# A change to a kernel

A Trainium2 kernel in Tile for eight cores. Each change is traced through the code before it is run; then its result is given, and at the end why.

## The inputs

The reference program's inputs, by name, type and shape, before any split over the cores:

~~~text
x: bfloat16 [32, 512, 64]
adj: bfloat16 [512, 512]
L0_gnn_weight_self: bfloat16 [64, 64]
L0_gnn_weight_neighbor: bfloat16 [64, 64]
L0_gnn_bias: bfloat16 [64]
L1_gnn_net_params: bfloat16 [8192]
L2_gnn_W: bfloat16 [64, 64]
L2_gnn_a: bfloat16 [128]
L3_gnn_Wh: bfloat16 [8, 64, 128]
L3_gnn_bh: bfloat16 [8, 128]
L3_gnn_W_out: bfloat16 [1024, 64]
L3_gnn_b_out: bfloat16 [64]
~~~

## The kernel

This version passes the check below.

~~~python
from concourse import mybir, bass
from concourse.masks import make_identity
F32 = mybir.dt.float32
BF = mybir.dt.bfloat16
F16 = mybir.dt.float16
AF = mybir.ActivationFunctionType
ALU = mybir.AluOpType
AX = mybir.AxisListType
P = 128
T = 4
N = 512
F = 64
H = 8
D = 128
NB = 4
BIG2 = -9000000000000000.0
BIG3 = -1e16
def input_shard_spec():
    return {"x": (("core_a", "core_b", "hbm"), None, None)}
def kernel(tc, ins, outs):
    nc = tc.nc
    V, S, G, PE = nc.vector, nc.scalar, nc.gpsimd, nc.tensor
    out = outs[0]
    with (
        tc.sbuf_pool(name="const", bufs=1) as cp,
        tc.sbuf_pool(name="state", bufs=1) as sp,
        tc.sbuf_pool(name="work", bufs=2) as wp,
        tc.sbuf_pool(name="small", bufs=4) as mp,
        tc.psum_pool(name="ps_s", bufs=4) as ps_s,
        tc.psum_pool(name="ps_a", bufs=2) as ps_a,
        tc.psum_pool(name="ps_o", bufs=1) as ps_o,
        tc.psum_pool(name="ps_h", bufs=1) as ps_h,
    ):
        S.preload_act_table_set("natural_log_exp_and_others")
        xin = cp.tile([P, NB, T, F], BF, name="xin")
        nc.sync.dma_start(out=xin[:], in_=ins["x"][:, :, :].rearrange("b (p t) f -> p b t f", t=T))
        adjn = wp.tile([P, T, N], BF, name="pts", bufs=4)
        nc.sync.dma_start(out=adjn[:], in_=ins["adj"][:, :].rearrange("(p t) m -> p t m", t=T))
        idf = cp.tile([P, P], F32, name="idf")
        make_identity(nc, idf[:])
        idb = cp.tile([P, P], BF, name="idb")
        G.tensor_copy(idb[:], idf[:])
        idh = cp.tile([P, P], F16, name="idh")
        G.tensor_copy(idh[:], idf[:])
        bWs = cp.tile([P, 2, F], BF, name="bWs")
        bWn = cp.tile([P, 2, F], BF, name="bWn")
        bW1 = cp.tile([P, 2, 2, F], BF, name="bW1")
        V.memset(bWs[:], 0.0)
        V.memset(bWn[:], 0.0)
        V.memset(bW1[:], 0.0)
        npv = ins["L1_gnn_net_params"][:].rearrange("(l f g) -> f l g", l=2, f=F)
        WhP = cp.tile([P, H // 2, D], BF, name="WhP")
        WhZ = cp.tile([P, H // 2, 2, D], BF, name="WhZ")
        G.memset(WhZ[:], 0.0)
        wv = ins["L3_gnn_Wh"][:, :, :].rearrange("(i two) c d -> two c i d", two=2)
        b0 = cp.tile([P, 2, F], BF, name="b0")
        V.memset(b0[:], 0.0)
        b0v = ins["L0_gnn_bias"][:].rearrange("(o f) -> o f", o=1)
        for h in range(2):
            sl = slice(h * F, (h + 1) * F)
            nc.sync.dma_start(out=bWs[sl, h, :], in_=ins["L0_gnn_weight_self"][:, :])
            nc.sync.dma_start(out=bWn[sl, h, :], in_=ins["L0_gnn_weight_neighbor"][:, :])
            nc.sync.dma_start(out=b0[0:1, h, :], in_=b0v)
        for h in range(2):
            nc.sync.dma_start(out=bW1[h * F:(h + 1) * F, :, h, :], in_=npv)
        W2d = cp.tile([F, 2, F], BF, name="W2d")
        for h in range(2):
            nc.sync.dma_start(out=W2d[:, h, :], in_=ins["L2_gnn_W"][:, :])
        a2 = cp.tile([F, 2], BF, name="a2")
        with nc.allow_non_contiguous_dma("small"):
            nc.sync.dma_start(out=a2[:], in_=ins["L2_gnn_a"][:].rearrange("(k f) -> f k", k=2))
        for h in range(2):
            nc.sync.dma_start(out=WhP[h * F:(h + 1) * F, :, :], in_=wv[h])
            nc.sync.dma_start(out=WhZ[h * F:(h + 1) * F, :, h, :], in_=wv[h])
        bhn = cp.tile([H, D], BF, name="bhn")
        nc.sync.dma_start(out=bhn[:], in_=ins["L3_gnn_bh"][:, :])
        Wout = cp.tile([P, H, F], BF, name="Wout")
        nc.sync.dma_start(out=Wout[:], in_=ins["L3_gnn_W_out"][:, :].rearrange("(h d) f -> d h f", h=H))
        bout = cp.tile([P, F], BF, name="bout")
        nc.sync.dma_start(out=bout[:], in_=ins["L3_gnn_b_out"][:].rearrange("(o f) -> o f", o=1).to_broadcast([P, F]))
        dum = cp.tile([P, 2 * P], BF, name="dum")
        V.memset(dum[:], 0.0)
        ones = cp.tile([P, P], BF, name="ones")
        V.memset(ones[:], 0.0)
        V.memset(ones[0:1, :], 1.0)
        eps = cp.tile([P, 1], F32, name="eps")
        V.memset(eps[:], 1e-5)
        adjv = adjn[:].rearrange("p t (q j) -> p t j q", j=T)
        adjT = cp.tile([P, T, N], BF, name="adjT")
        def transpose_adj():
            for j in range(T):
                pt = ps_s.tile([P, 2 * N], BF, name="pq")
                for t in range(T):
                    PE.transpose(pt[:, t * P:(t + 1) * P], adjv[:, t, j, :], idb[:])
                S.copy(adjT[:, j, :], pt[:, 0:N])
            for t in range(T):
                G.tensor_copy(adjp[:, t, :].rearrange("p (j q) -> p j q", j=T), adjv[:, t])
        adjp = cp.tile([P, T, N], BF, name="adjp")
        mask3 = wp.tile([P, T, N], F16, name="p", bufs=3)
        mask3b = cp.tile([P, T, N], BF, name="mask3b")
        adjm = cp.tile([P, T, N], BF, name="adjm")
        mb2 = cp.tile([P, T, N], BF, name="mb2")
        nid = cp.tile([P, P], BF, name="nid")
        W2T = cp.tile([P, 2, F], BF, name="W2T")
        wa1 = cp.tile([P, 2, N], F16, name="wa1")
        wa2 = cp.tile([P, 2, P], F16, name="wa2")
        bhT = cp.tile([P, H], F32, name="bhT")
        crow = cp.tile([P, T, F], BF, name="crow")
        M = cp.tile([P, H // 2, F], BF, name="M")
        A = cp.tile([P, H // 2, P], BF, name="A")
        G.memset(A[:], 0.0)
        G.memset(W2T[:], 0.0)
        G.memset(wa1[:], 0.0)
        G.memset(wa2[:], 0.0)
        rhs = [[cp.tile([P, 8, N], F16, name="rhs%d%d" % (k, e)) for e in range(2)] for k in range(2)]
        Z = [[cp.tile([P, N], BF, name="z%d%d" % (k, e)) for e in range(2)] for k in range(2)]
        def warm(n):
            ph = ps_h.tile([P, T, F], F32, name="ph")
            for _ in range(n):
                PE.matmul(ph[:].rearrange("p t f -> p (t f)"), dum[:, 0:P], dum[:], start=True, stop=True)
        def masks():
            V.tensor_scalar(mask3[:], adjp[:], 0.0, None, ALU.is_equal)
            V.tensor_scalar(nid[:], idf[:], BIG3, None, ALU.mult)
            for k in range(2):
                for e in range(2):
                    dst = slice(F, P) if e == 0 else slice(0, F)
                    rv = rhs[k][e][dst, :, :].rearrange("p (t o) n -> p t o n", o=2)
                    for o in range(2):
                        nc.sync.dma_start(out=rv[:, :, o, :], in_=mask3[o * F:(o + 1) * F, :, :])
                    lo = F if e == 0 else 0
                    G.tensor_copy(Z[k][e][dst, :].rearrange("p (k n) -> p k n", n=F),
                                  nid[dst, lo:lo + F].unsqueeze(1).to_broadcast([F, 8, F]))
            V.tensor_scalar(mb2[:], adjp[:], 0.0, BIG2, ALU.is_le, ALU.mult)
            V.tensor_scalar(mask3b[:], adjp[:], 0.0, None, ALU.is_equal)
        def setup_l2():
            pt = ps_s.tile([P, 2 * N], BF, name="pq")
            PE.transpose(pt[:, 0:F], W2d[:].rearrange("o k f -> o (k f)"), idb[0:F, 0:F])
            S.copy(W2T[0:F, 0, :], pt[0:F, 0:F])
            S.copy(W2T[F:P, 1, :], pt[F:P, 0:F])
            pa = ps_s.tile([P, N], F32, name="pq")
            PE.matmul(pa[:, 0:2], W2d[:].rearrange("o k f -> o (k f)"), a2[:], start=True, stop=True)
            wac = mp.tile([P, 2], F32, name="wac", bufs=1)
            S.copy(wac[:], pa[:, 0:2])
            for b in range(2):
                sl = slice(b * F, (b + 1) * F)
                G.tensor_copy(wa2[sl, b, :], wac[sl, 1:2].to_broadcast([F, P]))
                G.tensor_copy(wa1[sl, b, :], wac[sl, 0:1].to_broadcast([F, N]))
        bhb = cp.tile([P, H], BF, name="bhb")
        wt = cp.tile([P, N], BF, name="wt")
        def setup_l3():
            pt = ps_a.tile([P, 2 * N], BF, name="pa")
            PE.transpose(pt[:, 0:H], bhn[:], idb[0:H, 0:H])
            S.copy(bhb[:], pt[:, 0:H])
            S.activation(bhT[:], pt[:, 0:H], AF.Copy, scale=0.99)
            yield
            pt = ps_a.tile([P, 2 * N], BF, name="pa")
            for i in range(H // 2):
                PE.transpose(pt[:, i * P:(i + 1) * P], WhP[:, i, :], idb[:])
            S.copy(wt[:], pt[:, 0:N])
            yield
            pa = ps_a.tile([P, N], F32, name="pa")
            for h in range(H):
                PE.matmul(pa[0:1, 0:F], bhb[:, h:h + 1], Wout[:, h, :], start=(h == 0), stop=(h == H - 1))
            G.memset(crow[:], 0.0)
            S.activation(crow[0:1], pa[0:1, 0:F].unsqueeze(1).to_broadcast([1, T, F]), AF.Copy, scale=0.01)
            yield
            pa = ps_a.tile([P, N], F32, name="pa")
            for h in range(H):
                w = wt[:, h * F:(h + 1) * F]
                PE.matmul(pa[0:F, h * F:(h + 1) * F], w, w, start=True, stop=True)
            S.copy(A[0:F].rearrange("c i d -> c (i d)"), pa[0:F, :])
            yield
            pa = ps_a.tile([P, N], F32, name="pa")
            for h in range(H):
                PE.matmul(pa[(h % 2) * F:(h % 2 + 1) * F, (h // 2) * F:(h // 2 + 1) * F], wt[:, h * F:(h + 1) * F],
                          Wout[:, h, :], start=True, stop=True)
            S.activation(M[:].rearrange("p i f -> p (i f)"), pa[:, 0:H // 2 * F], AF.Copy, scale=0.01)
            yield
        def ln_stats(xv, nb):
            st = mp.tile([P, nb * T, 6], F32, name="ln_s")
            mv = mp.tile([P, nb, T, 2], F32, name="ln_m")
            for b in range(nb):
                for t in range(T):
                    V.bn_stats(st[:, b * T + t, :], xv[:, b, t, :])
            for b in range(nb):
                for t in range(T):
                    V.bn_aggr(mv[:, b, t, :], st[:, b * T + t, :])
            return mv
        def ln_rstd(mv, nb):
            lv = mp.tile([P, nb, T], F32, name="ln_l")
            S.activation(lv[:], mv[:, :, :, 1], AF.Ln, bias=eps[:])
            r = mp.tile([P, nb, T], F32, name="ln_r")
            S.activation(r[:], lv[:], AF.Exp, scale=-0.5)
            return r
        def ln_center(xv, mv, E):
            c = wp.tile([P, T, F], F32, name="ln_c")
            E.tensor_tensor(c[:], xv, mv[:, :, 0:1].to_broadcast([P, T, F]), ALU.subtract)
            return c
        def ln_apply(c, r, hv):
            V.scalar_tensor_tensor(hv, c[:], 0.0, r.unsqueeze(2).to_broadcast([P, T, F]), ALU.max, ALU.mult)
        def layernorm(xv, hv):
            mv = ln_stats(xv, 2)
            c = [ln_center(xv[:, b], mv[:, b], (V, G)[b]) for b in range(2)]
            r = ln_rstd(mv, 2)
            for b in range(2):
                ln_apply(c[b], r[:, b], hv[:, :, b, :])
        def transpose_pair(src, dst, idn, dt):
            pt = ps_a.tile([P, 2 * N], dt, name="pa")
            for t in range(T):
                PE.transpose(pt[:, t * P:(t + 1) * P], src[:, t, :], idn[:])
            S.copy(dst[:], pt[:, 0:N])
        def normalise(u, dst):
            V.tensor_tensor(dst, u.po[:, :, 0:F], u.r[:].unsqueeze(2).to_broadcast([P, T, F]), ALU.mult)
        def adj_mul(h):
            pa = ps_a.tile([P, N], F32, name="pa")
            for j in range(T):
                PE.matmul(pa[:], h[:, j, :], adjT[:, j, :], start=(j == 0), stop=(j == T - 1))
            return pa
        xs = [[sp.tile([P, 2, T, F], F32, name="x%d_%d" % (i, k)) for i in (1, 2, 3)] for k in range(2)]
        st = {}
        def flat(v):
            return v.rearrange("p b f -> p (b f)")
        def prologue(k):
            xv = xin[:, 2 * k:2 * k + 2]
            x1, x2, x3 = xs[k]
            h = wp.tile([P, T, 2, F], F16, name="h")
            layernorm(xv, h)
            yield
            pa = adj_mul(h[:].rearrange("p t b f -> p t (b f)"))
            ts = wp.tile([P, N], F16, name="ts")
            S.copy(ts[:], pa[:])
            hT = wp.tile([P, N], F16, name="hT")
            transpose_pair(h[:].rearrange("p t b f -> p t (b f)"), hT, idh, F16)
            po = ps_s.tile([P, T, 2, F], F32, name="pq")
            for t in range(T):
                o, tl = flat(po[:, t]), slice(t * P, (t + 1) * P)
                PE.matmul(o, ones[:], flat(b0[:]), start=True, stop=False)
                PE.matmul(o, ts[:, tl], flat(bWn[:]), start=False, stop=False)
                PE.matmul(o, hT[:, tl], flat(bWs[:]), start=False, stop=True)
            yield
            V.tensor_tensor(x1[:], xv, po[:].rearrange("p t b f -> p b t f"), ALU.add)
            h = wp.tile([P, T, 2, F], F16, name="h")
            layernorm(x1, h)
            yield
            pa = adj_mul(h[:].rearrange("p t b f -> p t (b f)"))
            ts = wp.tile([P, N], F16, name="ts")
            S.copy(ts[:], pa[:])
            po = ps_s.tile([P, T, 2, F], F32, name="pq")
            for t in range(T):
                PE.matmul(flat(po[:, t]), ts[:, t * P:(t + 1) * P], flat(bW1[:, 0]), start=True, stop=True)
            z = wp.tile([P, T, P], BF, name="z")
            S.activation(z[:], po[:].rearrange("p t b f -> p t (b f)"), AF.Relu)
            yield
            pa = adj_mul(z)
            tz = wp.tile([P, N], BF, name="tz")
            S.copy(tz[:], pa[:])
            po = ps_s.tile([P, T, 2, F], F32, name="pq")
            for t in range(T):
                PE.matmul(flat(po[:, t]), tz[:, t * P:(t + 1) * P], flat(bW1[:, 1]), start=True, stop=True)
            yield
            for b in range(2):
                V.scalar_tensor_tensor(x2[:, b], po[:, :, b, :], 0.0, x1[:, b], ALU.max, ALU.add)
            h = wp.tile([P, T, 2, F], F16, name="h")
            layernorm(x2, h)
            yield
            hT = wp.tile([P, N], F16, name="hT2")
            transpose_pair(h[:].rearrange("p t b f -> p t (b f)"), hT, idh, F16)
            po = ps_s.tile([P, T, 2, F], F32, name="pq")
            for t in range(T):
                PE.matmul(flat(po[:, t]), hT[:, t * P:(t + 1) * P], flat(W2T[:]), start=True, stop=True)
            wh = wp.tile([P, 2, T, F + 1], F16, name="wh")
            G.memset(wh[:, :, :, F:F + 1], 1.0)
            S.copy(wh[:, :, :, 0:F].rearrange("p b t f -> p t b f"), po[:])
            st[k] = (hT, wh)
            yield
        tasks = {}
        def add(slot, fn, prio=3):
            tasks.setdefault(slot, []).append((prio, fn))
        taken = set()
        used = set()
        def free(g):
            while g in used:
                g += 1
            used.add(g)
            return g
        def window(g):
            while taken & {g, g + 1, g + 2}:
                g += 1
            taken.update((g, g + 1, g + 2))
            return g
        def add_back(u, g, rv, done, short=False):
            g = window(g)
            def av(ts):
                if 0 in ts:
                    u.po = ps_o.tile([P, T, F + 1], F32, name="po")
                for t in ts:
                    for j in range(T):
                        PE.matmul(u.po[:, t, :], u.pts[:, t * T + j, :], rv()[:, j, :], start=(j == 0), stop=(j == T - 1))
            def rec():
                u.r = mp.tile([P, T], F32, name="rec")
                V.reciprocal(u.r[:], u.po[:, :, F])
            if short:
                add(g, lambda: av(range(T)), 0)
                add(g + 1, rec, 0)
                add(g + 1, done, 2)
                return g
            add(g, lambda: av((0, 1)), 0)
            add(g + 1, lambda: av((2, 3)), 0)
            add(g + 2, rec, 0)
            add(g + 3, done, -1)
            return g
        def add_transpose(u, g, dma, lag=9, last=False):
            if dma:
                def go():
                    u.pts = wp.tile([P, T * T, P], F16, name="pts", bufs=4)
                    nc.sync.dma_start_transpose(out=u.pts[:], in_=u.p[:].rearrange("p t m -> p (t m)"))
                add(g, go, 2)
                return g + lag
            def half(v):
                if v == 0:
                    u.pts = wp.tile([P, T * T, P], F16, name="pts", bufs=4)
                pt = ps_s.tile([P, 2 * N], F16, name="pq")
                for c in range(8):
                    t, j = 2 * v + c // T, c % T
                    PE.transpose(pt[:, c * P:(c + 1) * P], u.p[:, t, j * P:(j + 1) * P], idh[:])
                u.pt = pt
                if last:
                    evac(v)
            def evac(v):
                pt = u.pt
                dv = u.pts[:, 8 * v:8 * v + 8, :].rearrange("p c n -> p (c n)")
                if v and last:
                    S.copy(dv[:, 0:N], pt[:, 0:N])
                    V.tensor_copy(dv[:, N:], pt[:, N:])
                elif v:
                    S.copy(dv, pt[:])
                else:
                    V.tensor_copy(dv, pt[:])
            if last:
                add(g, lambda: half(0))
                add(g + 2, lambda: half(1))
                return g + 3
            for v in range(2):
                add(g + 2 * v, lambda v=v: half(v))
                add(g + 2 * v, lambda v=v: evac(v))
            return g + 3
        class Obj:
            pass
        def soft(u, t):
            if t == 0:
                u.p = wp.tile([P, T, N], F16, name="p", bufs=3)
            pq = u.pq[t]
            sc = wp.tile([P, N], F32, name="lg", bufs=6)
            mx = mp.tile([P, 1], F32, name="mx", bufs=8)
            V.tensor_tensor_reduce(sc[:], pq[:], adjm[:, t, :], 1.0, -3.0e38, ALU.mult, ALU.max, mx[:])
            nm = mp.tile([P, 1], F32, name="nm", bufs=8)
            G.tensor_scalar(nm[:], mx[:], -1.0, None, ALU.mult)
            S.activation(u.p[:, t, :], sc[:], AF.Exp, bias=nm[:])
        LEAD = 2
        HEADS = 22
        FS = ((2, 3, 4, 5), (6, 7, 8, 9), (16, 17, 18, 19), (32, 34, 36, 38))
        DOUBLE = ((0, 2), (0, 2), (0, 2), ())
        PROS = ((6, 5), (8, 5), (11, 5), (13, 0))
        def l2_unit(b, fs, double):
            u = Obj()
            early = b == 0
            es = [f + 1 for f in fs] if early else [fs[-1] + 1 + t for t in range(T)]
            x2, x3 = xs[b // 2][1][:, b % 2], xs[b // 2][2][:, b % 2]
            def scores(t):
                hT = st[b // 2][0]
                if t == 0:
                    u.pq, u.p2 = {}, {}
                    u.lg = {}
                    u.mx = mp.tile([P, T], F32, name="mx2")
                pq = u.pq[t] = ps_s.tile([P, N], F32, name="pq")
                PE.matmul(pq[:], hT[:, t * P:(t + 1) * P], wa1[:, b % 2, :], start=True, stop=False)
                PE.matmul(pq[:], wa2[:, b % 2, :], hT[:], start=False, stop=True)
            def top(t):
                u.lg[t] = wp.tile([P, N], F32, name="lg", bufs=6)
                V.tensor_tensor_reduce(u.lg[t][:], u.pq[t][:], mb2[:, t, :], 1.0, -3.0e38, ALU.add, ALU.max, u.mx[:, t:t + 1])
            def leaky(t):
                if t not in double:
                    V.scalar_tensor_tensor(u.lg[t][:], u.lg[t][:], 0.2, u.lg[t][:], ALU.mult, ALU.max)
            def mid(ts):
                m2 = mp.tile([P, T], F32, name="m2")
                V.scalar_tensor_tensor(m2[:, ts], u.mx[:, ts], 0.2, u.mx[:, ts], ALU.mult, ALU.max)
                if ts.start == 0:
                    u.nm = mp.tile([P, T], F32, name="m1")
                    u.p = wp.tile([P, T, N], F16, name="p", bufs=3)
                V.tensor_scalar(u.nm[:, ts], m2[:, ts], -1.0, None, ALU.mult)
            def ex(t):
                S.activation(u.p[:, t, :], u.lg[t][:], AF.Exp, bias=u.nm[:, t:t + 1])
                if t in double:
                    p2 = wp.tile([P, N], F16, name="p2", bufs=2)
                    S.activation(p2[:], u.lg[t][:], AF.Exp, bias=u.nm[:, t:t + 1], scale=0.2)
                    u.p2[t] = p2
            def larger(t):
                V.tensor_tensor(u.p[:, t, :], u.p[:, t, :], u.p2[t][:], ALU.max)
            def done():
                u.hp = wp.tile([P, T, F], F32, name="hp")
                normalise(u, u.hp[:])
                u.mn = wp.tile([P, T, F], F32, name="mn", bufs=1)
                V.tensor_scalar(u.mn[:], u.hp[:], 0.0, None, ALU.min)
            def done2():
                S.activation(u.mn[:], u.mn[:], AF.Exp)
                V.scalar_tensor_tensor(x3, u.hp[:], 0.0, x2, ALU.max, ALU.add)
            def done3():
                V.scalar_tensor_tensor(x3, u.mn[:], -1.0, x3, ALU.add, ALU.add)
            low = 0 if early else 3.5
            for t in range(T):
                add(fs[t] - LEAD, lambda t=t: scores(t), 1)
                add(fs[t], lambda t=t: top(t), 1 + low)
                if early:
                    add(fs[t], lambda t=t: mid(slice(t, t + 1)), 1.5)
                add(fs[t], lambda t=t: leaky(t), 2 + low)
                add(es[t], lambda t=t: ex(t), 1)
                if t in double:
                    add(es[t] + 2, lambda t=t: larger(t), -1)
                if t and fs[t] < HEADS:
                    add(fs[t], lambda: warm(2), 4)
            if not early:
                add(fs[-1], lambda: mid(slice(0, T)), 6)
            gb = add_back(u, add_transpose(u, es[-1] + 1, True, (3, 5, 7, 8)[b]), lambda: st[b // 2][1][:, b % 2], done, True)
            add(gb + 2, done2, 0)
            add(gb + 3, done3, -1)
            return gb + 3
        Bs = {}
        def l3_start(bi, g, gaps):
            B = Bs[bi] = Obj()
            B.x3 = xs[bi // 2][2][:, bi % 2]
            B.R = rhs[bi % 2]
            def s0():
                B.h = wp.tile([P, T, F + 1], F16, name="h3", bufs=3)
                G.memset(B.h[:, :, F:F + 1], 1.0)
                B.mv = ln_stats(B.x3.unsqueeze(1), 1)
            def s0b():
                B.c = ln_center(B.x3, B.mv[:, 0], V if bi == 0 else G)
                B.r = ln_rstd(B.mv, 1)
            def s0c():
                ln_apply(B.c, B.r[:, 0], B.h[:, :, 0:F])
                B.hh = wp.tile([P, T, 2, F], F16, name="hh")
                (V if bi == 0 else G).tensor_copy(B.hh[:], B.h[:, :, 0:F].unsqueeze(2).to_broadcast([P, T, 2, F]))
            def s1():
                B.hT = wp.tile([P, N], F16, name="hT3")
                if bi == 0:
                    transpose_pair(B.hh[:].rearrange("p t b f -> p t (b f)"), B.hT, idh, F16)
                else:
                    nc.sync.dma_start_transpose(out=B.hT[:].rearrange("c (t n) -> c t n", t=T), in_=B.hh[:].rearrange("p t b f -> p (t b f)"))
                B.cat = wp.tile([P, H, N], BF, name="cat")
                B.oT = [wp.tile([P, N], F16, name="oT", bufs=8) for i in range(H // 2)]
                B.on = {}
            def copies():
                for e in range(2):
                    sl = slice(e * F, (e + 1) * F)
                    nc.sync.dma_start(out=B.R[e][sl, :, :], in_=B.hT[sl, :].unsqueeze(1).to_broadcast([F, 8, N]))
            add(g, s0)
            add(g + gaps[0], s0b)
            add(g + gaps[1], s0c)
            B.ready = g + gaps[2] + (0 if bi == 0 else 8)
            if bi == 0:
                used.add(B.ready)
            add(g + gaps[2], s1, 0 if bi == 0 else 1.5)
            add(g + gaps[2] + (0 if bi == 0 else 4), copies, 1.5)
        def l3_q(bi, i, g):
            B = Bs[bi]
            def go():
                pa = ps_a.tile([P, N], F32, name="pa")
                PE.matmul(pa[:], A[:, i, :], B.hT[:], start=True, stop=True)
                B.zs = wp.tile([P, N], BF, name="zs")
                S.copy(B.zs[:], pa[:])
            def put(e, c):
                sl, cl = slice(e * F, (e + 1) * F), slice(c * N // 2, (c + 1) * N // 2)
                G.tensor_copy(Z[i % 2][e][sl, cl], B.zs[sl, cl])
            lim = max(g - 6, B.ready + 1)
            while g in used:
                g -= 1
            assert g >= lim
            used.add(g)
            add(g, go)
            for k in range(4):
                add(g + 2 + k // 2, lambda k=k: put(k // 2, k % 2), 2)
        def head_unit(bi, hd, g, dma):
            B = Bs[bi]
            u = Obj()
            u.pq = {}
            i, e = hd // 2, hd % 2
            def scores(t):
                zz = Z[i % 2][e]
                pq = u.pq[t] = ps_s.tile([P, N], F32, name="pq")
                for o in range(2):
                    blk = 2 * t + o
                    PE.matmul(pq[o * F:(o + 1) * F, :], zz[:, blk * F:(blk + 1) * F], B.R[e][:, blk, :], start=True, stop=True)
            def done():
                if e == 0:
                    B.on[i] = wp.tile([P, T, 2, F], F16, name="on")
                normalise(u, B.on[i][:, :, e, :])
            def ot():
                u.pt = ps_a.tile([P, 2 * N], F16, name="pa")
                for t in range(T):
                    PE.transpose(u.pt[:, t * P:(t + 1) * P], B.on[i][:, t].rearrange("p b f -> p (b f)"), idh[:])
            def ot2():
                V.tensor_copy(B.oT[i][:], u.pt[:, 0:N])
            def wh(k):
                pa = ps_a.tile([P, N], F32, name="pa")
                PE.matmul(pa[:], WhZ[:, i, k, :], B.oT[i][:], start=True, stop=True)
                S.activation(B.cat[:, 2 * i + k, :], pa[:], AF.Relu, bias=bhT[:, 2 * i + k:2 * i + k + 1], scale=0.99)
            def h2():
                if i == 0:
                    B.ph = ps_h.tile([P, T, F], F32, name="ph")
                    PE.matmul(B.ph[:].rearrange("p t f -> p (t f)"), ones[:], crow[:].rearrange("p t f -> p (t f)"), start=True, stop=False)
                for t in range(T):
                    tl = slice(t * P, (t + 1) * P)
                    PE.matmul(B.ph[:, t, :], B.oT[i][:, tl], M[:, i, :], start=False, stop=False)
                    for k in range(2):
                        PE.matmul(B.ph[:, t, :], B.cat[:, 2 * i + k, tl], Wout[:, 2 * i + k, :], start=False, stop=(i == H // 2 - 1 and t == T - 1 and k == 1))
            if e == 0:
                l3_q(bi, i, g - 6)
            for t in range(T):
                add(g + t - t % 2 - LEAD, lambda t=t: scores(t), 1)
                add(g + t, lambda t=t: soft(u, t), 1)
            gb = add_transpose(u, g + T - 1, dma)
            gb = add_back(u, gb, lambda: B.h, done)
            if e == 1:
                if dma:
                    add(gb + 3, lambda: nc.sync.dma_start_transpose(
                        out=B.oT[i][:].rearrange("c (t n) -> c t n", t=T), in_=B.on[i][:].rearrange("p t b f -> p (t b f)")), 1)
                    gb += 9
                else:
                    gb = free(gb + 5)
                    add(gb, ot, 0)
                    add(gb + 2, ot2, -1)
                    gb += 3
                for k in range(2):
                    gb = free(gb + k)
                    add(gb, lambda k=k: wh(k))
                gb += 4
                add(gb, h2)
            return gb
        def out_pre(bi, g):
            B = Bs[bi]
            last = bi == NB - 1
            def hi():
                B.hl = wp.tile([P, 6 * T * F], BF, name="hl", bufs=1)
                B.tt = wp.tile([P, 3, T, P], BF, name="tt", bufs=1)
                B.t = [B.tt[:, k].rearrange("c t n -> c (t n)") for k in range(3)]
                if last:
                    B.hv4 = B.hl[:, 0:4 * T * F].rearrange("p (t k o f) -> p t k o f", t=T, k=2, o=2)
                    B.hi = B.hv4[:, :, 0, 0, :]
                    S.copy(B.hv4[:, :, 0, :, :], B.ph[:].unsqueeze(2).to_broadcast([P, T, 2, F]))
                else:
                    B.hv6 = B.hl[:].rearrange("p (k t o f) -> p k t o f", k=3, t=T, o=2)
                    B.hi = B.hv6[:, 1, :, 0, :]
                    S.copy(B.hi, B.ph[:])
            def lo():
                B.hv = wp.tile([P, T, F + 1], BF, name="hv")
                G.memset(B.hv[:, :, F:F + 1], 1.0)
                if last:
                    V.tensor_tensor(B.hv4[:, :, 1, :, :], B.ph[:].unsqueeze(2).to_broadcast([P, T, 2, F]), B.hv4[:, :, 0, :, :], ALU.subtract)
                    value()
                else:
                    V.tensor_tensor(B.hv6[:, 2, :, 0, :], B.ph[:], B.hi, ALU.subtract)
            def dup(i):
                to, fr = (((1, 1), (1, 0)), ((0, 0), (1, 0)), ((2, 1), (2, 0)), ((0, 1), (2, 0)))[i]
                G.tensor_copy(B.hv6[:, to[0], :, to[1], :], B.hv6[:, fr[0], :, fr[1], :])
            def value():
                G.tensor_tensor(B.hv[:, :, 0:F], B.hi, bout[:].unsqueeze(1).to_broadcast([P, T, F]), ALU.add)
            def tr_dma():
                nc.sync.dma_start_transpose(out=B.tt[:].rearrange("c k t n -> c (k t) n"), in_=B.hl[:])
            def tr(k):
                B.pt = ps_a.tile([P, 2 * N], BF, name="pa")
                for t in range(T):
                    off = (1, 0, 2)[k] * F
                    PE.transpose(B.pt[:, t * P:(t + 1) * P], B.hv4[:, t].rearrange("p k o f -> p (k o f)")[:, off:off + P], idb[:])
            def tr2(k):
                (V.tensor_copy if k == 1 else S.copy)(B.t[k], B.pt[:, 0:N])
            late = 0 if last else 2
            add(g + 1 + late // 2, hi, 2)
            add(g + 3 + late, lo, -1)
            g += 4 + late
            if not last:
                for i in range(4):
                    add(g - 1 + i, lambda i=i: dup(i))
                add(g + 3, value)
                add(g + 3, tr_dma, 1)
                return g + 10
            for k in range(3):
                g = free(g + (k == 0))
                add(g, lambda k=k: tr(k))
                g += 1
                add(g, lambda k=k: tr2(k), 2)
            return g + 1
        def out_unit(bi, g, dma, ob):
            B = Bs[bi]
            u = Obj()
            u.pq = {}
            def scores(t):
                pq = u.pq[t] = ps_s.tile([P, N], F32, name="pq")
                tl = slice(t * P, (t + 1) * P)
                PE.matmul(pq[:], nid[:], mask3b[:, t, :], start=True, stop=False)
                PE.matmul(pq[:], B.t[0][:, tl], B.t[1], start=False, stop=False)
                PE.matmul(pq[:], B.t[0][:, tl], B.t[2], start=False, stop=True)
            def done():
                y = wp.tile([P, T, F], F32, name="y", bufs=1)
                normalise(u, y[:])
                yl = wp.tile([P, T, F], F32, name="yl", bufs=1)
                E = V if bi == NB - 1 else G
                add(gb + 4, lambda: V.scalar_tensor_tensor(yl[:], y[:], 0.01, y[:], ALU.mult, ALU.max))
                add(gb + 5, lambda: E.tensor_tensor(ob.rearrange("p (t f) -> p t f", t=T), yl[:], B.x3, ALU.add))
            for t in range(T):
                add(g + t - t % 2 - LEAD, lambda t=t: scores(t), 1)
                add(g + t, lambda t=t: soft(u, t), 1)
            gb = add_transpose(u, g + T - 1, dma, last=bi == NB - 1)
            gb = add_back(u, gb, lambda: B.hv, done)
            return gb + 3
        pros = [prologue(0), prologue(1)]
        def pre():
            warm(20)
            next(pros[0])
            transpose_adj()
            for k, w in ((0, 3), (1, 0), (0, 12), (3, 0), (1, 0), (0, 3), (2, 0), (0, 3), (0, 14), (0, 8), (1, 0)):
                if k < 2:
                    next(pros[k])
                    warm(w)
                elif k == 2:
                    masks()
                else:
                    setup_l2()
        obs = [sp.tile([P, NB - 1, T * F], BF, name="ob0"), sp.tile([P, 1, T * F], BF, name="ob1")]
        evs = [sp.tile([P, 8, NB - 1, T * F], BF, name="ev0"), sp.tile([P, 8, 1, T * F], BF, name="ev1")]
        ov = out[:, :, :].rearrange("(r b) (p t) f -> p r b (t f)", b=NB, t=T)
        for i, prio in PROS:
            used.add(i)
            add(i, lambda: next(pros[1]), prio)
        rest = setup_l3()
        for _ in range(5):
            add(free(6), lambda: next(rest), 4)
        for t in range(T):
            add(10 + t, lambda t=t: G.tensor_tensor(adjm[:, t, :], adjp[:, t, :], mask3b[:, t, :], ALU.add), 5)
        x3_ready = {}
        for b in range(NB):
            x3_ready[b] = l2_unit(b, FS[b], DOUBLE[b])
        l3_start(0, x3_ready[0], (0, 1, 2))
        print("ready", x3_ready, Bs[0].ready)
        g = Bs[0].ready + 7
        ready = {}
        for b in range(NB):
            for hd in range(H):
                dma = b < NB - 1 or hd < 6
                for o in [o for o in ready if ready[o] <= g - LEAD]:
                    del ready[o]
                    out_unit(o, g, dma, obs[0][:, o, :])
                    g += T
                if hd == 2 and b < NB - 1:
                    l3_start(b + 1, g, (1, 4, 5))
                last = head_unit(b, hd, g, dma)
                g += T
            if b == NB - 1 and ready:
                (o,) = ready
                g = max(g, ready.pop(o) + LEAD)
                out_unit(o, g, False, obs[0][:, o, :])
            ready[b] = out_pre(b, last)
        g = ready[NB - 1] + LEAD
        out_unit(NB - 1, g, False, obs[1][:, 0, :])
        ET = mybir.EngineType
        with tc.manual_schedule(engines={ET.PE, ET.DVE, ET.Activation, ET.Pool}):
            pre()
            slot = 0
            while slot <= max(tasks):
                for _, fn in sorted(tasks.get(slot, ()), key=lambda z: z[0]):
                    fn()
                slot += 1
        for k, (b0_, nb) in enumerate(((0, NB - 1), (NB - 1, 1))):
            ev = evs[k]
            with tc.collective(replica_groups=[list(range(8))], shared_outs=[ev[:]], sems=1) as cc:
                (recv,) = cc.sems
                cc.remote_dma_broadcast_einops(ev[:].rearrange("p r b f -> p r (b f)"), obs[k][:].rearrange("p b f -> p (b f)"),
                                               remote_sem=recv, repeat="R p f -> S p R f")
                cc.wait_inc(recv, 16, acquire=[ev[:]])
            for b in range(nb):
                nc.sync.dma_start(out=ov[:, :, b0_ + b, :], in_=ev[:, :, b, :])
~~~

## The check

Each version is built for the chip and then run in the instruction-level simulator with its race detector on. The run must end, and the outputs must be finite and agree with the reference within bounds. A version can fail by a data race, a semaphore race, a deadlock, NaN or inf, wrong values, a read of memory that it has not written, or a refusal by the build. The simulator fills memory that was never written with NaN and refuses most reads of bytes that still belong to an earlier tile. Tile gives a tile its slot at its first write; tiles of one tag take their slots in the order in which the code first writes them, while other ready work may be reordered; a deadlock over slots is found when the kernel is built.

## Change 1, to the kernel above

~~~diff
--- before.py
+++ after.py
@@ -15,6 +15,7 @@
 NB = 4
 BIG2 = -9000000000000000.0
 BIG3 = -1e16
+SLOPE = 0.01
 def input_shard_spec():
     return {"x": (("core_a", "core_b", "hbm"), None, None)}
 def kernel(tc, ins, outs):
@@ -149,20 +150,9 @@
         wt = cp.tile([P, N], BF, name="wt")
         def setup_l3():
             pt = ps_a.tile([P, 2 * N], BF, name="pa")
-            PE.transpose(pt[:, 0:H], bhn[:], idb[0:H, 0:H])
-            S.copy(bhb[:], pt[:, 0:H])
-            S.activation(bhT[:], pt[:, 0:H], AF.Copy, scale=0.99)
-            yield
-            pt = ps_a.tile([P, 2 * N], BF, name="pa")
             for i in range(H // 2):
                 PE.transpose(pt[:, i * P:(i + 1) * P], WhP[:, i, :], idb[:])
             S.copy(wt[:], pt[:, 0:N])
-            yield
-            pa = ps_a.tile([P, N], F32, name="pa")
-            for h in range(H):
-                PE.matmul(pa[0:1, 0:F], bhb[:, h:h + 1], Wout[:, h, :], start=(h == 0), stop=(h == H - 1))
-            G.memset(crow[:], 0.0)
-            S.activation(crow[0:1], pa[0:1, 0:F].unsqueeze(1).to_broadcast([1, T, F]), AF.Copy, scale=0.01)
             yield
             pa = ps_a.tile([P, N], F32, name="pa")
             for h in range(H):
@@ -170,11 +160,22 @@
                 PE.matmul(pa[0:F, h * F:(h + 1) * F], w, w, start=True, stop=True)
             S.copy(A[0:F].rearrange("c i d -> c (i d)"), pa[0:F, :])
             yield
+            pt = ps_a.tile([P, 2 * N], BF, name="pa")
+            PE.transpose(pt[:, 0:H], bhn[:], idb[0:H, 0:H])
+            S.copy(bhb[:], pt[:, 0:H])
+            S.copy(bhT[:], pt[:, 0:H])
+            yield
+            pa = ps_a.tile([P, N], F32, name="pa")
+            for h in range(H):
+                PE.matmul(pa[0:1, 0:F], bhb[:, h:h + 1], Wout[:, h, :], start=(h == 0), stop=(h == H - 1))
+            G.memset(crow[:], 0.0)
+            S.activation(crow[0:1], pa[0:1, 0:F].unsqueeze(1).to_broadcast([1, T, F]), AF.Copy, scale=SLOPE / (1 - SLOPE))
+            yield
             pa = ps_a.tile([P, N], F32, name="pa")
             for h in range(H):
                 PE.matmul(pa[(h % 2) * F:(h % 2 + 1) * F, (h // 2) * F:(h // 2 + 1) * F], wt[:, h * F:(h + 1) * F],
                           Wout[:, h, :], start=True, stop=True)
-            S.activation(M[:].rearrange("p i f -> p (i f)"), pa[:, 0:H // 2 * F], AF.Copy, scale=0.01)
+            S.activation(M[:].rearrange("p i f -> p (i f)"), pa[:, 0:H // 2 * F], AF.Copy, scale=SLOPE / (1 - SLOPE))
             yield
         def ln_stats(xv, nb):
             st = mp.tile([P, nb * T, 6], F32, name="ln_s")
@@ -358,13 +359,13 @@
             S.activation(u.p[:, t, :], sc[:], AF.Exp, bias=nm[:])
         LEAD = 2
         HEADS = 22
-        FS = ((2, 3, 4, 5), (6, 7, 8, 9), (16, 17, 18, 19), (32, 34, 36, 38))
-        DOUBLE = ((0, 2), (0, 2), (0, 2), ())
-        PROS = ((6, 5), (8, 5), (11, 5), (13, 0))
+        FS = ((2, 3, 4, 5), (6, 7, 8, 9), (20, 22, 24, 26), (40, 42, 44, 46))
+        DOUBLE = ((0, 2), (0, 2), (), ())
+        PROS = ((6, 5), (8, 5), (15, 5), (17, 0))
         def l2_unit(b, fs, double):
             u = Obj()
             early = b == 0
-            es = [f + 1 for f in fs] if early else [fs[-1] + 1 + t for t in range(T)]
+            es = [f + 1 for f in fs] if early else [fs[-1] + (3 if b == 1 else 1) + t for t in range(T)]
             x2, x3 = xs[b // 2][1][:, b % 2], xs[b // 2][2][:, b % 2]
             def scores(t):
                 hT = st[b // 2][0]
@@ -503,7 +504,11 @@
             def wh(k):
                 pa = ps_a.tile([P, N], F32, name="pa")
                 PE.matmul(pa[:], WhZ[:, i, k, :], B.oT[i][:], start=True, stop=True)
-                S.activation(B.cat[:, 2 * i + k, :], pa[:], AF.Relu, bias=bhT[:, 2 * i + k:2 * i + k + 1], scale=0.99)
+                bias = bhT[:, 2 * i + k:2 * i + k + 1]
+                if k and i % 2:
+                    V.tensor_scalar(B.cat[:, 2 * i + k, :], pa[:], bias, 0.0, ALU.add, ALU.max)
+                else:
+                    S.activation(B.cat[:, 2 * i + k, :], pa[:], AF.Relu, bias=bias)
             def h2():
                 if i == 0:
                     B.ph = ps_h.tile([P, T, F], F32, name="ph")
@@ -546,19 +551,19 @@
                 if last:
                     B.hv4 = B.hl[:, 0:4 * T * F].rearrange("p (t k o f) -> p t k o f", t=T, k=2, o=2)
                     B.hi = B.hv4[:, :, 0, 0, :]
-                    S.copy(B.hv4[:, :, 0, :, :], B.ph[:].unsqueeze(2).to_broadcast([P, T, 2, F]))
+                    S.activation(B.hv4[:, :, 0, :, :], B.ph[:].unsqueeze(2).to_broadcast([P, T, 2, F]), AF.Copy, scale=1 - SLOPE)
                 else:
                     B.hv6 = B.hl[:].rearrange("p (k t o f) -> p k t o f", k=3, t=T, o=2)
                     B.hi = B.hv6[:, 1, :, 0, :]
-                    S.copy(B.hi, B.ph[:])
+                    S.activation(B.hi, B.ph[:], AF.Copy, scale=1 - SLOPE)
             def lo():
                 B.hv = wp.tile([P, T, F + 1], BF, name="hv")
                 G.memset(B.hv[:, :, F:F + 1], 1.0)
                 if last:
-                    V.tensor_tensor(B.hv4[:, :, 1, :, :], B.ph[:].unsqueeze(2).to_broadcast([P, T, 2, F]), B.hv4[:, :, 0, :, :], ALU.subtract)
+                    V.scalar_tensor_tensor(B.hv4[:, :, 1, :, :], B.ph[:].unsqueeze(2).to_broadcast([P, T, 2, F]), 1 - SLOPE, B.hv4[:, :, 0, :, :], ALU.mult, ALU.subtract)
                     value()
                 else:
-                    V.tensor_tensor(B.hv6[:, 2, :, 0, :], B.ph[:], B.hi, ALU.subtract)
+                    V.scalar_tensor_tensor(B.hv6[:, 2, :, 0, :], B.ph[:], 1 - SLOPE, B.hi, ALU.mult, ALU.subtract)
             def dup(i):
                 to, fr = (((1, 1), (1, 0)), ((0, 0), (1, 0)), ((2, 1), (2, 0)), ((0, 1), (2, 0)))[i]
                 G.tensor_copy(B.hv6[:, to[0], :, to[1], :], B.hv6[:, fr[0], :, fr[1], :])
@@ -632,8 +637,8 @@
             used.add(i)
             add(i, lambda: next(pros[1]), prio)
         rest = setup_l3()
-        for _ in range(5):
-            add(free(6), lambda: next(rest), 4)
+        for i in (7, 9, 24, 25, 28):
+            add(free(i), lambda: next(rest), 4)
         for t in range(T):
             add(10 + t, lambda t=t: G.tensor_tensor(adjm[:, t, :], adjp[:, t, :], mask3b[:, t, :], ALU.add), 5)
         x3_ready = {}
~~~

### Trace

1. Hunks, in order.
 - `SLOPE = 0.01` is a new name.
 - `setup_l3` is reordered: `wt`, `A`, `bhb`/`bhT`, `crow`, `M` (tag `pa` of `ps_a`). `bhT` loses its 0.99; `crow` and `M` use `SLOPE / (1 - SLOPE)`.
 - `FS`, `DOUBLE`, `PROS` move units 2 and 3 and two prologue steps; unit 1's `es` starts two slots later (tags `pq`, `lg`, `p`, `pts`, `po`).
 - `wh` drops scale 0.99; for odd `i` with `k` = 1 VectorE does add and max.
 - `hi` and `lo` scale `B.ph` by `1 - SLOPE`.
 - The `setup_l3` steps go to slots 7, 9, 24, 25, 28.

2. Setup order. Does every read of `A`, `wt`, `bhT`, `crow`, `M` follow its write in the code? When `free(i)` runs, `used` holds 6, 8, 15, 17, so 7, 9, 24, 25, 28 are given unchanged. Slot 7 writes `wt`, 9 writes `A` from `wt`, 24 writes `bhb` and `bhT`, 25 reads `bhb` and writes `crow`, 28 reads `wt` and writes `M`. There are five yields and five calls. First readers are needed from the schedule.

3. Unit 0 has es 3..6, transpose at 7, lag 3, window 10..12, so `x3_ready[0]` = 13. `l3_start(0, 13, (0, 1, 2))` puts s0 at 13, s0b and s0c at 14, s1 at 15. `B.ready` = 15 and the first head is at g = 22. `l3_q(0, 0, 16)`: lim = max(10, 16) = 16 and slot 16 is unused, so the assert holds with nothing to spare. Its `go` reads `A` (slot 9) and `B.hT` (slot 15). The next, `l3_q(0, 1, 24)`, finds 24 used and takes 23, with lim 18. Its puts fall at 25 and 26, ahead of the scores at 28. Later ones: 32, 40, 48, then 56 is used, giving 55 against lim 50; 64 and 63 are used, giving 62 against lim 58. No assert trips in these.

4. Prologue 1: `pre` makes three `next(pros[1])` calls and `PROS` four, for seven yields. The step at 17 sets `st[1]`; unit 2's first scores are at 20 - 2 = 18. The step at 8 leaves `po` in tag `pq`, read only by the step at 15. Could holding it starve the four buffers? Unit 1's scores end at slot 7 and its tops at 9; from 9 to 15 no line takes `pq`, since `s1` and setup use `ps_a`. The buffer is back before 17.

5. `pq` while unit 2 overlaps heads. Head 22 scores at 20, 20, 22, 22 and softs at 22..25; unit 2 scores at 18, 20, 22, 24 and tops at 20, 22, 24, 26. At slot 20 the first-write order is l2(1), h0, h1 with l2(0) live: four. At 22 l2(2) needs one, and top(0) at slot 20 has freed it. Then soft(0) is issued, and h2, h3 wait for h0 and for l2(1), whose top(1) is in slot 22 at priority 4.5. Neither VectorE instruction waits for h2 or h3, so PE only waits. Middle trip, slot 24: l2(3), then head 26's pair, freed by soft(1), soft(2) and top(2) in turn. Unit 3 at 40 repeats the phase modulo 4. No cycle.

6. `lg` has six buffers. Unit 1 fills four at 6..9 and frees them at 12..15; nothing else writes the tag before slot 20. Unit 2 fills four at 20..26, freed by `ex` at 27..30, leaving two for the softs, whose scratch is read by the next ACT Exp. ACT reaches `ex` after softs that need only those two. Unit 2's `leaky` covers all t, as `DOUBLE[2]` is empty; `larger` and `u.p2` drop out together.

7. `p` and `larger`: unit 1's es is 12..15; `larger(2)` is at 16, priority -1, and the transpose of `u.p` at 16, priority 2. The write precedes the read in code, so Tile orders it. `p` is first written at 22, 26, 27 (unit 2), 30; each predecessor's transpose (25, 29, 31) frees one. The write at 34 meets a tile whose transpose is already in code.

8. Windows. Unit 1: 16 + 5 = 21..23. Unit 2: 31 + 7 = 38..40. Unit 3: 51 + 8 = 59..61. Heads: 34, then 38 moves to 41, then 44, 47, 50, 54, 58 moves to 62, 65, 68, 71. Tag `po` has one buffer and the windows stay disjoint. `pts`, four buffers: at 37 live are head 26, unit 2, head 30, plus the new one; at 51 heads 38, 42, 46 plus unit 3; at 57 heads 46 and 50, unit 3 and the new one. Each time at most four. Where the DMA does wait, the releasing `av` is earlier work.

9. First readers: head 26 has gb = 41, so its transpose of `B.on` is at 44, `wh` at 50 and 51, `h2` at 55. `bhT` (24), `crow` (25), `M` (28) are all written by then. `x3_ready[1]` = 24 before s0 at 30; `x3_ready[2]` = 41 before 62; `x3_ready[3]` = 62 before the block at about 94. Core 0's last h2 is at 79, `hi` at 81, `lo` at 84, and batch 1's first `h2` takes `ph` at 85. The added `warm` guard `fs[t] < HEADS` admits nothing new: t = 0 is excluded and 22 is not below 22.

10. Values: before, 0.99·relu(pa + bh) + 0.01·(linear). Now relu(pa + bh) + (0.01/0.99)·linear sits in `ph`, and `hi` and `lo` are its only readers. Both multiply by 0.99, so hi + lo restores the old sum; `value` adds an unscaled `bout` to scaled `B.hi`. Both `crow` and `M` were changed, so bias and weight parts agree.

11. Operands. `V.tensor_scalar(..., pa[:], bias, 0.0, ALU.add, ALU.max)` has one PSUM tensor, an fp32 [P, 1] pointer and bf16 output in SBUF. The Trainium skill's VectorE page allows a [P, 1] operand or an immediate as scalars. The two `scalar_tensor_tensor` calls have one PSUM input (`B.ph`) and one SBUF input, within the PSUM page's one-PSUM-input rule; both start at partition 0. ACT Copy with a scale from PSUM already occurs for `M`.

12. A last question on `lo` for the last batch: its first operand is `[P, T, 2, F]` with a zero step, three free dimensions, plus an immediate. The other `scalar_tensor_tensor` calls have at most two. The Trainium skill's scalar-operand page says the tensor-tensor layout holds three 3-D patterns with no immediate; it does not state the layout of this instruction. Output and second input have adjacent o and f, so they reduce to two dimensions, but the broadcast does not. A refusal here is possible and stays open.

13. Weighing: ordering, slots and algebra close with the lines above. The read of `A` by `go` at slot 16 is closed by `A` written at slot 9. The open risk is the broadcast operand of step 12, a build refusal if the layout is narrower. The forecast is that the version passes.

Verdict before the run: it passes the check (chance of passing: 68 in 100).

### Result

The version was refused by the build.

~~~text
AssertionError: scalar_tensor_tensor: in0 lowers to [[256, 128], [64, 4], [0, 2], [1, 64]], which has 3 free dimensions of more than one element; the compiler back end takes at most two besides the partition dimension (contiguous dimensions merge: slice or rearrange the operand so that they do, or issue one scalar_tensor_tensor per outer index) (the compiler back end: "ScalarTensorTensor instruction requires 2D or 3D inputs")
~~~

## Trying a fix

Step 12 found this fault: the refused in0 is `B.ph` in `lo` for the last batch, whose pattern [64, 4], [0, 2], [1, 64] keeps 3 free dimensions against the limit of two. A repair must issue one instruction per copy index o, keeping `1 - SLOPE`.

~~~diff
--- before.py
+++ after.py
@@ -561,5 +561,6 @@
                 G.memset(B.hv[:, :, F:F + 1], 1.0)
                 if last:
-                    V.scalar_tensor_tensor(B.hv4[:, :, 1, :, :], B.ph[:].unsqueeze(2).to_broadcast([P, T, 2, F]), 1 - SLOPE, B.hv4[:, :, 0, :, :], ALU.mult, ALU.subtract)
+                    for o in range(2):
+                        V.scalar_tensor_tensor(B.hv4[:, :, 1, o, :], B.ph[:], 1 - SLOPE, B.hv4[:, :, 0, o, :], ALU.mult, ALU.subtract)
                     value()
                 else:
~~~

Each of the two instructions reads `B.ph[:]` without a zero step and touches `B.hv4` in t and f only, so no operand keeps more than two free dimensions. Together they write both copies of the low part with the same arithmetic. No tile or slot is added. The remaining risk is a second fault that the refusal hid, such as a slot deadlock from the moved units or values outside the bounds; the trace closed both, so a pass is likely. Chance of passing: 85 in 100.

The patched version passed the check.

The run confirms that the patched version passes the check; it was not run on a chip. The patch cures the fault for the check and gives up only one instruction covering both copies. The words "A repair must issue one instruction per copy index o" are too strong: one per t would also leave in0 two free dimensions, [0, 2] and [1, 64].

## Why change 1 failed

The deciding rule comes from the message: the compiler back end limits the free dimensions of a `scalar_tensor_tensor` operand, counted after contiguous ones merge. The same broadcast stood in the passing kernel and was protected by its instruction: `tensor_tensor` was accepted with it. The `S.activation` in `hi` takes the broadcast too, and the patch leaves it in a version that passes.

On a chip. The build refuses this version, so no program exists and nothing reaches a chip.

The trace in hindsight. Step 12 found the exact operand and counted its free dimensions, then left a refusal "possible and stays open"; step 13 still forecast a pass. Unchecked was whether what `tensor_tensor` accepts carries over to an instruction that also holds an immediate. Step 12 had the warning in hand: every other `scalar_tensor_tensor` has at most two free dimensions, so the kernel's passing run showed nothing for three. Step 11 called the operands sound from the PSUM and partition rules alone, before dimensions were counted.

Step 9 is also wrong in a detail. The guard `fs[t] < HEADS` was not added; it stood in the passing kernel. There unit 2's 17, 18, 19 lay below 22 and gave three `warm(2)` calls; with 22, 24, 26 they vanish. That affects only dummy matmuls.

Step 9's "Core 0's last h2" should read batch 0's: 79 is the last `h2` of `bi` = 0. Step 3 puts `s0b` one slot late: `add(g + gaps[0], s0b)` with g = 13 and `gaps[0]` = 0 places it at 13, after `s0`, while `s0c` is at 14 and `s1` at 15 as stated. The patched version leaves the schedule of slots unchanged, and its pass bears out the forecast of steps 3 to 8 that no slot deadlock arises.

To carry over. When a `tensor_tensor` becomes a `scalar_tensor_tensor`, count each operand's free dimensions again after merging: a zero-step broadcast between two real dimensions does not merge, and the new instruction takes at most two.
